# A change to a kernel

A Trainium2 kernel in Tile for eight cores. Each change is traced through the code before it is run; then its result is given, and at the end why.

## The inputs

From the reference program:

~~~python
kernel_name = 'mk_seq_preln_d1_jaxref_r8_9f2772'
_drawn_inputs = setup_float32
def setup_float32(seed: int=0):
    np.random.seed(seed)
    _w = jnp.asarray
    def _L0_attn_setup():
        import jax, jax.numpy as jnp
        import numpy as np
        NUM_HEADS = 1
        LN_EPS = 1e-05
        key = jax.random.key(0)
        ks = jax.random.split(key, 4)
        B, L, D = (8, 512, 128)
        x = jax.random.normal(ks[0], (B, L, D), dtype=jnp.float32)
        qkv_w = jax.random.normal(ks[1], (3 * D, D), dtype=jnp.float32) * np.float32(np.sqrt(1.0 / D))
        qkv_b = jnp.zeros((3 * D,), dtype=jnp.float32)
        proj_w = jax.random.normal(ks[2], (D, D), dtype=jnp.float32) * np.float32(np.sqrt(1.0 / D))
        proj_b = jnp.zeros((D,), dtype=jnp.float32)
        return {'x': x, 'norm_w': jnp.ones((D,), dtype=jnp.float32), 'norm_b': jnp.zeros((D,), dtype=jnp.float32), 'qkv_w': qkv_w, 'qkv_b': qkv_b, 'proj_w': proj_w, 'proj_b': proj_b}
    _L0_attn_in = _L0_attn_setup()
    def _L0_ffn_setup():
        import jax, jax.numpy as jnp
        import numpy as np
        E, D, F = (8, 128, 512)
        B, S = (4, 256)
        def _layernorm(x, g, b, eps=1e-05):
            mu = jnp.mean(x, axis=-1, keepdims=True)
            var = jnp.var(x, axis=-1, keepdims=True)
            return (x - mu) * jax.lax.rsqrt(var + eps) * g + b
        key = jax.random.key(0)
        ks = jax.random.split(key, 5)
        return {'input_features': jax.random.normal(ks[0], (B, S, D), jnp.float32), 'centroids': jax.random.normal(ks[1], (E, D), jnp.float32) * 0.1, 'ln_g': jnp.ones((E, D), jnp.float32), 'ln_b': jnp.zeros((E, D), jnp.float32), 'w1': jax.random.normal(ks[2], (E, F, D), jnp.float32) * (1.0 / np.sqrt(D).astype(np.float32)), 'b1': jnp.zeros((E, F), jnp.float32), 'w2': jax.random.normal(ks[3], (E, D, F), jnp.float32) * (1.0 / np.sqrt(F).astype(np.float32)), 'b2': jnp.zeros((E, D), jnp.float32)}
    _L0_ffn_in = _L0_ffn_setup()
    _d = {'L0_attn_x': _L0_attn_in['x'], 'L0_attn_norm_w': _L0_attn_in['norm_w'], 'L0_attn_norm_b': _L0_attn_in['norm_b'], 'L0_attn_qkv_w': _L0_attn_in['qkv_w'], 'L0_attn_qkv_b': _L0_attn_in['qkv_b'], 'L0_attn_proj_w': _L0_attn_in['proj_w'], 'L0_attn_proj_b': _L0_attn_in['proj_b'], 'L0_ffn_centroids': _L0_ffn_in['centroids'], 'L0_ffn_ln_g': _L0_ffn_in['ln_g'], 'L0_ffn_ln_b': _L0_ffn_in['ln_b'], 'L0_ffn_w1': _L0_ffn_in['w1'], 'L0_ffn_b1': _L0_ffn_in['b1'], 'L0_ffn_w2': _L0_ffn_in['w2'], 'L0_ffn_b2': _L0_ffn_in['b2']}
    _x0 = _d['L0_attn_x']
    _d['L0_attn_x'] = jax.random.normal(jax.random.fold_in(jax.random.key(0), 1), (16, 256, 128), dtype=_x0.dtype)
    del _x0
    return _d
def setup_float32(seed=0):
    import zlib
    import numpy as np
    out = dict(_drawn_inputs(seed))
    spreads = {'L0_attn_norm_w': (1.0, 0.2),
     'L0_attn_norm_b': (0.0, 0.1),
     'L0_attn_qkv_b': (0.0, 0.1),
     'L0_attn_proj_b': (0.0, 0.1),
     'L0_ffn_ln_g': (1.0, 0.2),
     'L0_ffn_ln_b': (0.0, 0.41),
     'L0_ffn_b1': (0.0, 0.422),
     'L0_ffn_b2': (0.0, 0.305)}
    factors = {}
    for name, (base, spread) in spreads.items():
        noise = np.random.default_rng([zlib.crc32(name.encode()), seed]).standard_normal(out[name].shape)
        drawn = base * np.exp(spread * noise) if base else spread * noise
        out[name] = jnp.asarray(drawn.astype(out[name].dtype))
    for name, factor in factors.items():
        out[name] = (out[name] * factor).astype(out[name].dtype)
    return out
def setup_inputs():
    return {k: jnp.asarray(v).astype(jnp.bfloat16) for k, v in setup_float32(0).items()}
~~~

## The kernel

This version passes the check below.

~~~python
import math
import concourse.bass as bass
from concourse import mybir
from concourse.libnrt import PhysicalAddress
from concourse.replica_groups import get_dma_mask_from_physical, logical_to_physical_core_id
FP32 = mybir.dt.float32
BF16 = mybir.dt.bfloat16
FP16 = mybir.dt.float16
I16 = mybir.dt.int16
I32 = mybir.dt.int32
ACTF = mybir.ActivationFunctionType
ALU = mybir.AluOpType
AX = mybir.AxisListType
EPS = 1e-5
CAP = 64
ALLAX = ("core_a", "core_b", "hbm")
def input_shard_spec():
    return {
        "L0_attn_x": (ALLAX, None, None),
        "L0_ffn_ln_g": (ALLAX, None),
        "L0_ffn_ln_b": (ALLAX, None),
        "L0_ffn_w1": (ALLAX, None, None),
        "L0_ffn_b1": (ALLAX, None),
        "L0_ffn_w2": (ALLAX, None, None),
    }
def bf16(v):
    m, e = math.frexp(v)
    return math.ldexp(round(m * 256), e - 8)
def kernel(tc, ins, outs):
    nc = tc.nc
    out = outs[0]
    groups = [list(range(8))]
    x = ins["L0_attn_x"]
    ET = mybir.EngineType
    with (
        tc.sbuf_pool(name="sb", bufs=1) as sb,
        tc.psum_pool(name="ps", bufs=7) as ps,
        tc.psum_pool(name="psd", bufs=1) as psd,
        tc.manual_schedule(engines={ET.PE, ET.Activation, ET.DVE, ET.Pool}),
    ):
        def T(shape, dt, name):
            return sb.tile(shape, dt, name=name)
        def PS(dt=FP32):
            n = 512 if dt == FP32 else 1024
            return ps.tile([128, n], dt, name="ps", tag="ps")
        mm = nc.tensor.matmul
        tr = nc.tensor.transpose
        V, A, G = nc.vector, nc.scalar, nc.gpsimd
        xb = T([128, 4, 128], BF16, "xb")
        nc.sync.dma_start(
            out=xb[:].rearrange("p (n j) d -> p n j d", j=2),
            in_=x[:, :, :].rearrange("n (p j) d -> p n j d", j=2),
        )
        warm = T([128, 1], FP32, "warm")
        V.memset(warm[:], 1.0)
        A.activation(out=warm[:], in_=warm[:], func=ACTF.Exp)
        wqkv = T([128, 3, 128], BF16, "wqkv")
        A.dma_start(out=wqkv[:], in_=ins["L0_attn_qkv_w"][:, :].rearrange("(c p) d -> p c d", p=128))
        def zeros(eng, t):
            eng.memset(t.bitcast(FP32), 0.0)
        def col(name, src, eng):
            t = T([128, 1], BF16, name)
            eng.dma_start(out=t[:], in_=src.rearrange("(p o) -> p o", o=1))
            return t
        def row0(name, src, n, eng):
            t = T([128, n], BF16, name)
            zeros(V, t[:])
            eng.dma_start(out=t[0:1, :], in_=src)
            return t
        nwc = col("nwc", ins["L0_attn_norm_w"][:], nc.sync)
        w1s = T([128, 4, 128], BF16, "w1s")
        A.dma_start(out=w1s[:], in_=ins["L0_ffn_w1"][0, :, :].rearrange("(p c) d -> p c d", c=4))
        nbc = col("nbc", ins["L0_attn_norm_b"][:], nc.sync)
        bqp = row0("bqp", ins["L0_attn_qkv_b"][:].rearrange("(o f) -> o f", o=1), 384, nc.sync)
        b1p = row0("b1p", ins["L0_ffn_b1"][:, :], 512, nc.sync)
        c8 = T([128, 128], BF16, "c8")
        zeros(V, c8[:])
        nc.sync.dma_start(out=c8[0:8, :], in_=ins["L0_ffn_centroids"][:, :])
        wp = T([128, 128], BF16, "wp")
        nc.sync.dma_start(out=wp[:], in_=ins["L0_attn_proj_w"][:, :])
        pbc = col("pbc", ins["L0_attn_proj_b"][:], nc.sync)
        w2s = T([128, 512], BF16, "w2s")
        nc.sync.dma_start(out=w2s[:], in_=ins["L0_ffn_w2"][0, :, :])
        b2q = T([128, 4, 128], BF16, "b2q")
        zeros(V, b2q[:])
        for i in range(4):
            nc.sync.dma_start(out=b2q[8 * i:8 * i + 8, i, :], in_=ins["L0_ffn_b2"][:, :])
        b2p = T([128, 1024], BF16, "b2p")
        ohT = T([128, 128], BF16, "ohT")
        ohs = T([128, 128], BF16, "ohs")
        ident = T([128, 128], BF16, "ident")
        zeros(G, ident[:])
        G.affine_select(out=ident[:], in_=ident[:], compare_op=ALU.not_equal, fill=1.0, base=0,
                        pattern=[[-1, 128]], channel_multiplier=1)
        idm = T([128, 128], FP16, "idm")
        zeros(G, idm[:])
        G.affine_select(out=idm[:], in_=idm[:], compare_op=ALU.not_equal, fill=1.0, base=-1,
                        pattern=[[-1, 128]], channel_multiplier=1)
        G.memset(idm[0:1, 0:127], -1.0)
        gc = col("gc", ins["L0_ffn_ln_g"][0, :], nc.gpsimd)
        lbc = col("lbc", ins["L0_ffn_ln_b"][0, :], nc.gpsimd)
        ones = T([128, 128], BF16, "ones")
        V.memset(ones[:], 1.0)
        e0 = T([128, 128], BF16, "e0")
        zeros(V, e0[:])
        V.memset(e0[0:1, :], 1.0)
        e127 = T([128, 128], BF16, "e127")
        zeros(V, e127[:])
        V.memset(e127[0:1, 127:128], 1.0)
        z = T([128, 4, 130], FP16, "z")
        V.memset(z[:, :, 128:129], 1.0)
        z2 = T([128, 4, 130], BF16, "z2")
        EPS2 = EPS * EPS / (1.0 + EPS)
        mcap = T([128, 1], FP32, "mcap")
        V.memset(mcap[:], -float(CAP))
        epc = T([128, 1], BF16, "epc")
        root = (128 * EPS2) ** 0.5
        hi = bf16(root)
        V.memset(epc[:], 0.0)
        V.memset(epc[0:1, :], hi)
        V.memset(epc[32:33, :], bf16(root - hi))
        ex = T([128, 4, 1], FP32, "ex")
        V.memset(ex[:], -0.5)
        exh = T([128, 4, 1], FP32, "exh")
        V.memset(exh[:], 0.5)
        bpt = T([128, 128], FP16, "bpt")
        zeros(V, bpt[:])
        icm = T([128, 137], FP16, "icm")
        V.memset(icm[:, 136:137], 1.0 / 128)
        id16 = T([128, 128], FP16, "id16")
        utri = T([128, 128], BF16, "utri")
        off = T([128, 32], BF16, "off")
        iop = T([128, 4], FP32, "iop")
        iot = T([128, 8 * CAP], I16, "iot")
        G.iota(iot[:], pattern=[[1, 8 * CAP]], base=0, channel_multiplier=0)
        scr = psd.tile([128, 512], FP32, name="scr", tag="scr")
        def keep_busy(k):
            for _ in range(k):
                mm(scr[:, 0:128], ident[:], ident[:], start=True, stop=True)
        def power(out, in0, eps, exponent, name, eng=G):
            t = T(list(in0.shape), FP32, name)
            eng.tensor_scalar(out=t[:], in0=in0, scalar1=eps, scalar2=None, op0=ALU.add)
            G.tensor_tensor(out=out, in0=t[:], in1=exponent, op=ALU.pow)
        keep_busy(20)
        st = T([128, 4, 6], FP32, "st")
        mv = T([128, 4, 2], FP32, "mv")
        s12 = T([128, 4, 1], FP32, "s12")
        r12 = T([128, 4, 1], FP32, "r12")
        r1 = T([128, 4, 1], FP32, "r1")
        nwf = T([128, 2], FP32, "nwf")
        ba = T([128, 128], FP16, "ba")
        be = T([128, 128], BF16, "be")
        rho = T([128, 4, 1], FP32, "rho")
        def half(n):
            return slice(2 * n, 2 * n + 2)
        def norm(i):
            V.tensor_scalar(out=z[:, i, 0:128], in0=xb[:, i, :], scalar1=mv[:, i, 0:1],
                            scalar2=r12[:, i, :], op0=ALU.subtract, op1=ALU.mult)
        def stats(i):
            V.bn_stats(out=st[:, i, :], in_=xb[:, i, :])
        def aggr(i):
            V.bn_aggr(out=mv[:, i, :], in_=st[:, i, :])
        def rstd(n):
            power(r12[:, half(n), :], mv[:, half(n), 1:2], EPS2, ex[:, half(n), :], f"vr{n}", V)
        stats(0)
        stats(1)
        aggr(0)
        aggr(1)
        V.tensor_copy(out=id16[:], in_=ident[:])
        rstd(0)
        stats(2)
        stats(3)
        V.tensor_copy(out=nwf[:, 0:1], in_=nwc[:])
        aggr(2)
        aggr(3)
        V.tensor_scalar(out=ba[:, 0:127], in0=idm[:, 0:127], scalar1=nwf[:, 0:1], scalar2=None, op0=ALU.mult)
        rstd(1)
        V.tensor_copy(out=ba[:, 127:128], in_=nbc[:])
        norm(0)
        norm(1)
        V.tensor_scalar(out=icm[:, 0:128], in0=id16[:], scalar1=-1.0 / 128, scalar2=None, op0=ALU.add)
        V.tensor_copy(out=nwf[:, 1:2], in_=gc[:])
        power(r1[:], mv[:, :, 1:2], EPS, ex[:], "v1", V)
        V.tensor_copy(out=be[:, 127:128], in_=lbc[:])
        V.tensor_scalar(out=be[:, 0:127], in0=idm[:, 0:127], scalar1=nwf[:, 1:2], scalar2=None, op0=ALU.mult)
        norm(2)
        norm(3)
        pt = PS(BF16)
        for c in range(3):
            tr(pt[:, c * 128:(c + 1) * 128], wqkv[:, c, :], ident[:])
        wT = T([128, 384], FP16, "wT")
        A.copy(out=wT[:], in_=pt[:, 0:384])
        keep_busy(3)
        pt1 = PS(BF16)
        for c in range(4):
            tr(pt1[:, c * 128:(c + 1) * 128], w1s[:, c, :], ident[:])
        w1T = T([128, 512], BF16, "w1T")
        pq = PS()
        mm(pq[:, 0:256], e127[:], bqp[:, 0:256], start=True, stop=False)
        mm(pq[:, 0:256], ba[:], wT[:, 0:256], start=False, stop=True)
        wqk = T([128, 256], FP16, "wqk")
        wv = T([128, 128], FP16, "wv")
        g = T([128, 2, 128], FP16, "g")
        t1 = T([128, 2, 128], FP16, "t1")
        nmx = T([128, 2], FP32, "nmx")
        pr = T([128, 2, 128], FP16, "pr")
        sm = T([128, 2], FP32, "sm")
        wsend = T([128, 2, 512], BF16, "wsend")
        dg = T([128, 4, 128], FP16, "dg")
        zT = T([128, 512], FP16, "zT")
        wpa = T([128, 138], FP16, "wpa")
        cb = T([128, 8], FP16, "cb")
        pg = [PS(), PS()]
        def gram(n):
            for j in range(2):
                zi = z[:, 2 * n + j, 1:129]
                mm(pg[n][:, 0:128], zi, zi, start=j == 0, stop=j == 1)
        def score(n):
            mm(pg[n][:, 256:384], wqk[:, 0:128], t1[:, n, :], start=True, stop=True)
        def neg_max(n):
            V.tensor_reduce(out=nmx[:, n:n + 1], in_=pg[n][:, 256:384], axis=AX.X, op=ALU.max, negate=True)
        def expo(n):
            A.activation(out=pr[:, n, :], in_=pg[n][:, 256:384], func=ACTF.Exp,
                         bias=nmx[:, n:n + 1], scale=1.0, accum_out=sm[:, n:n + 1])
        wall = [T([128, 8, 512], BF16, f"wall{k}") for k in range(2)]
        weights = tc.collective(replica_groups=groups, shared_outs=[w[:] for w in wall], sems=2)
        cw = weights.__enter__()
        incs = []
        def send_weights(k):
            incs.append(cw.remote_dma_broadcast_einops(wall[k][:], wsend[:, k, :], remote_sem=cw.sems[k],
                                                       repeat="R p f -> S p R f"))
        A.copy(out=wqk[:], in_=pq[:, 0:256])
        gram(0)
        A.activation(out=g[:, 0, :], in_=pg[0][:, 0:128], func=ACTF.Copy, scale=1.0 / 16)
        A.copy(out=w1T[:], in_=pt1[:, 0:512])
        pc = PS()
        mm(pc[:, 0:128], c8[:], ident[:], start=True, stop=True)
        ct = T([128, 8], FP16, "ct")
        pw1 = [PS(), PS()]
        for h in range(2):
            mm(pw1[h][:, 0:256], e127[:], b1p[:].rearrange("o (p c) -> o c p", c=4)[:, 2 * h:2 * h + 2, :],
               start=True, stop=False)
        mm(pg[0][:, 128:256], g[:, 0, :], wqk[:, 128:256], start=True, stop=True)
        gram(1)
        V.tensor_copy(out=ct[:], in_=pc[:, 0:8])
        A.copy(out=t1[:, 0, :], in_=pg[0][:, 128:256])
        V.reciprocal(out=s12[:], in_=r12[:])
        mm(pc[:, 128:136], icm[:, 0:128], ct[:], start=True, stop=True)
        V.tensor_scalar(out=g[:, 1, :], in0=pg[1][:, 0:128], scalar1=1.0 / 16, scalar2=None, op0=ALU.mult)
        score(0)
        for h in range(2):
            mm(pw1[h][:, 0:256], be[:], w1T[:, h * 256:(h + 1) * 256], start=False, stop=True)
        mm(pg[1][:, 128:256], g[:, 1, :], wqk[:, 128:256], start=True, stop=True)
        neg_max(0)
        V.tensor_copy(out=icm[:, 128:136], in_=pc[:, 128:136])
        A.copy(out=t1[:, 1, :], in_=pg[1][:, 128:256])
        V.tensor_copy(out=wsend[:, 0, 0:256], in_=pw1[0][:, 0:256])
        A.copy(out=wsend[:, 0, 256:512], in_=pw1[1][:, 0:256])
        send_weights(0)
        pp = PS()
        mm(pp[:, 0:137], wp[:], icm[:, 0:137], start=True, stop=True)
        mm(pp[:, 144:152], idm[:], icm[:, 128:136], start=True, stop=True)
        mm(pq[:, 256:384], bqp[:, 256:384], e127[:], start=True, stop=False)
        mm(pq[:, 256:384], wT[:, 256:384], ba[:], start=False, stop=True)
        score(1)
        V.scalar_tensor_tensor(out=rho[:], in0=r1[:], scalar=1.0, in1=s12[:], op0=ALU.add, op1=ALU.mult)
        expo(0)
        V.tensor_copy(out=wpa[:, 0:137], in_=pp[:, 0:137])
        neg_max(1)
        pz = PS(FP16)
        for i in range(4):
            tr(pz[:, i * 128:(i + 1) * 128], z[:, i, 1:129], id16[:])
        expo(1)
        V.tensor_copy(out=cb[:], in_=pp[:, 144:152])
        V.tensor_copy(out=bpt[:, 127:128], in_=pbc[:])
        A.copy(out=wv[:], in_=pq[:, 256:384])
        pt2 = PS(BF16)
        w2v = w2s[:].rearrange("d (p c) -> d c p", c=4)
        for c in range(4):
            tr(pt2[:, c * 128:(c + 1) * 128], w2v[:, c, :], ident[:])
        keep_busy(4)
        A.copy(out=zT[:], in_=pz[:, 0:512])
        wps = T([128, 2, 138], FP16, "wps")
        u = T([128, 2, 138], FP16, "u")
        m = T([128, 2, 138], FP16, "m")
        zc = T([128, 4, 8], FP32, "zc")
        pu = [PS(), PS()]
        def diag(i, eng):
            eng.tensor_scalar(out=dg[:, i, :], in0=id16[:], scalar1=rho[:, i, :], scalar2=None, op0=ALU.mult)
        for n in range(2):
            V.reciprocal(out=sm[:, n:n + 1], in_=sm[:, n:n + 1])
            V.tensor_scalar(out=wps[:, n, 0:137], in0=wpa[:, 0:137], scalar1=sm[:, n:n + 1], scalar2=None,
                            op0=ALU.mult)
            mm(pu[n][:, 0:137], pr[:, n, :], wps[:, n, 0:137], start=True, stop=True)
            keep_busy(2)
        po = [PS(), PS()]
        pov = [p[:].rearrange("p (j f) -> p j f", j=2) for p in po]
        def own(n):
            for j in range(2):
                mm(pov[n][:, j, 128:129], ones[:], epc[:], start=j == 0, stop=False)
            for j in range(2):
                mm(pov[n][:, j, 0:128], dg[:, 2 * n + j, :], z[:, 2 * n + j, 0:128], start=False, stop=False)
        diag(0, G)
        diag(1, G)
        V.tensor_copy(out=u[:, 0, 0:137], in_=pu[0][:, 0:137])
        for i in range(4):
            mm(pp[:, 160 + 8 * i:168 + 8 * i], zT[:, i * 128:(i + 1) * 128], cb[:], start=True, stop=True)
        A.copy(out=u[:, 1, 0:137], in_=pu[1][:, 0:137])
        A.copy(out=wsend[:, 1, 0:256], in_=pt2[:, 0:256])
        for n in range(2):
            mm(pu[n][:, 256:393], bpt[:], icm[:, 0:137], start=True, stop=False)
        for n in range(2):
            mm(pu[n][:, 256:393], wv[:], u[:, n, 0:137], start=False, stop=True)
            if n == 0:
                own(0)
        diag(2, V)
        diag(3, V)
        V.tensor_copy(out=m[:, 0, 0:137], in_=pu[0][:, 256:393])
        A.copy(out=m[:, 1, 0:137], in_=pu[1][:, 256:393])
        V.tensor_tensor(out=zc[:], in0=pp[:, 160:192].rearrange("p (i e) -> p i e", i=4),
                        in1=rho[:].to_broadcast([128, 4, 8]), op=ALU.mult)
        V.tensor_copy(out=wsend[:, 1, 256:512], in_=pt2[:, 256:512])
        G.affine_select(out=utri[:], in_=ones[:], compare_op=ALU.is_gt, fill=0.0, base=0,
                        pattern=[[1, 128]], channel_multiplier=-1)
        G.iota(off[:, 0:16].rearrange("p (j e) -> p j e", j=2), pattern=[[0, 2], [CAP, 8]], base=0,
               channel_multiplier=0, allow_small_or_imprecise_dtypes=True)
        G.iota(off[:, 16:32].rearrange("p (j k q) -> p j k q", j=2, q=2), pattern=[[0, 2], [2 * CAP, 4], [-CAP, 2]],
               base=CAP, channel_multiplier=0, allow_small_or_imprecise_dtypes=True)
        G.iota(iop[:], pattern=[[2 * CAP, 4]], base=0, channel_multiplier=1, allow_small_or_imprecise_dtypes=True)
        zeros(G, ohs[:])
        zeros(G, b2p[:])
        nc.sync.dma_start(out=b2p[127:128, :], in_=ins["L0_ffn_b2"][:, :].rearrange("(o e) d -> o (e d)", o=1))
        send_weights(1)
        for k in range(2):
            cw.wait_inc(cw.sems[k], incs[k], acquire=[wall[k][:]])
        weights.__exit__(None, None, None)
        own(1)
        pa = [PS(), PS()]
        pav = [p[:, 0:32].rearrange("p (j f) -> p j f", j=2) for p in pa]
        for n in range(2):
            for i in (2 * n, 2 * n + 1):
                mm(pav[n][:, i % 2, 0:9], zT[:, i * 128:(i + 1) * 128], m[:, n, 128:137], start=True, stop=True)
            for i in (2 * n, 2 * n + 1):
                mm(pov[n][:, i % 2, 0:128], zT[:, i * 128:(i + 1) * 128], m[:, n, 0:128], start=False, stop=i % 2 == 1)
        aff = T([128, 4, 8], FP32, "aff")
        mx = T([128, 4, 1], FP32, "mx")
        oh = T([128, 4, 8], BF16, "oh")
        sl = T([128, 4, 8], FP32, "sl")
        slot = T([128, 4, 1], FP32, "slot")
        slh = T([128, 4, 1], FP16, "slh")
        P = T([128, 4, 8 * CAP], BF16, "P")
        v2 = T([128, 4, 1], FP32, "v2")
        junk = T([128, 4, 130], BF16, "junk")
        m2 = T([128, 4, 1], FP32, "m2")
        sbc = T([128, 512], FP16, "sbc")
        cnt = T([128, 16], FP32, "cnt")
        for n in range(2):
            for i in (2 * n, 2 * n + 1):
                A.activation(out=junk[:, i, 0:129], in_=pov[n][:, i % 2, 0:129], func=ACTF.Square, scale=128 ** -0.5,
                             accum_out=v2[:, i, :])
            G.tensor_tensor(out=z2[:, half(n), 128:129], in0=v2[:, half(n), :], in1=exh[:, half(n), :], op=ALU.pow)
        for n in range(2):
            A.copy(out=z2[:, half(n), 0:128], in_=pov[n][:, :, 0:128])
        def r_aff(n):
            V.tensor_tensor(out=aff[:, half(n), :], in0=pav[n][:, :, 0:8], in1=zc[:, half(n), :], op=ALU.add)
        def r_max(n):
            V.tensor_reduce(out=mx[:, half(n), :], in_=aff[:, half(n), :], axis=AX.X, op=ALU.max)
        def r_hot(n):
            V.tensor_tensor(out=oh[:, half(n), :], in0=aff[:, half(n), :],
                            in1=mx[:, half(n), :].to_broadcast([128, 2, 8]), op=ALU.is_equal)
            mm(pa[n][:, 64:80], e0[:], off[:, 16 * n:16 * n + 16], start=True, stop=False)
            mm(pa[n][:, 64:80], utri[:], oh[:, half(n), :].rearrange("p i e -> p (i e)"), start=False, stop=False)
            mm(pa[n][:, 72:80], ones[:], oh[:, 2 * n, :], start=False, stop=True)
        def r_mean(n):
            V.tensor_tensor(out=m2[:, half(n), :], in0=pav[n][:, :, 8:9], in1=mv[:, half(n), 0:1], op=ALU.add)
        def r_slot(n):
            for i in (2 * n, 2 * n + 1):
                V.scalar_tensor_tensor(out=sl[:, i, :], in0=pa[n][:, 64 + 8 * (i % 2):72 + 8 * (i % 2)], scalar=1.0,
                                       in1=oh[:, i, :], op0=ALU.mult, op1=ALU.mult, accum_out=slot[:, i, :])
        def perm(i):
            V.tensor_scalar(out=P[:, i, :], in0=iot[:], scalar1=slot[:, i, :], scalar2=None, op0=ALU.is_equal)
        yf = T([128, 4, 128], FP32, "yf")
        A.copy(out=yf[:, half(0), :], in_=pov[0][:, :, 0:128])
        cm = T([128, 2], FP32, "cm")
        r_aff(0)
        r_max(0)
        keep_busy(6)
        r_hot(0)
        r_aff(1)
        r_max(1)
        r_slot(0)
        keep_busy(3)
        r_hot(1)
        perm(0)
        ohv = oh[:].rearrange("p (n j) e -> p n j e", j=2)
        pk = pa[0][:, 96:112].rearrange("p (n e) -> p n e", n=2)
        mm(pk, ones[:], ohv[:, :, 0, :], start=True, stop=False)
        mm(pk, ones[:], ohv[:, :, 1, :], start=False, stop=True)
        perm(1)
        r_slot(1)
        A.copy(out=slh[:], in_=slot[:])
        A.copy(out=yf[:, half(1), :], in_=pov[1][:, :, 0:128])
        perm(2)
        perm(3)
        V.tensor_tensor(out=ohs[:, 0:32].rearrange("p (i e) -> p i e", i=4), in0=oh[:],
                        in1=z2[:, :, 128:129].to_broadcast([128, 4, 8]), op=ALU.mult)
        r_mean(0)
        r_mean(1)
        keep_busy(6)
        r2 = T([128, 4, 1], FP32, "r2")
        al = T([128, 4, 1], FP32, "al")
        r2p = T([128, 4, 1], FP32, "r2p")
        vs = T([128, 4, 1], FP32, "vs")
        power(r2[:], v2[:], EPS - EPS2, ex[:], "vr2", V)
        G.tensor_tensor(out=al[:], in0=mx[:], in1=r2[:], op=ALU.mult)
        G.tensor_scalar(out=r2p[:], in0=r2[:], scalar1=1.0, scalar2=None, op0=ALU.add)
        zgs = T([128, 8, 128], BF16, "zgs")
        zgv = zgs[:].rearrange("p (k q) (h s) -> p k q h s", q=2, h=2)
        pgz = [PS(), PS(), PS()]
        pb = PS()
        gv = [p[:].rearrange("p (k q s) -> p k q s", k=4, q=2) for p in pgz]
        for i in range(2):
            mm(pgz[0][:], z2[:, i, 1:129], P[:, i, :], start=i == 0, stop=i == 1)
        for i in range(4):
            mm(pb[:, i * 128:(i + 1) * 128], slh[:, i, :].to_broadcast([128, 128]), id16[:], start=True, stop=True)
        for i in range(2, 4):
            for h in range(2):
                mm(pgz[1 + h][:, 0:256], z2[:, i, 1:129],
                   P[:, i, :].rearrange("p (k q s) -> p k q s", k=4, q=2)[:, :, 1 - h, :], start=i == 2, stop=i == 3)
            if i == 2:
                ptb = PS(BF16)
                tr(ptb[:, 0:128], ohs[:], ident[:])
        for q in range(2):
            A.copy(out=zgv[:, :, q, q, :], in_=gv[0][:, :, q, :])
        A.copy(out=ohT[:], in_=ptb[:, 0:128])
        V.tensor_copy(out=sbc[:], in_=pb[:])
        for k in (0, 2):
            V.tensor_copy(out=zgv[:, k:k + 2, 0, 1, :],
                          in_=pgz[1][:, k * 64:k * 64 + 128].rearrange("p (k s) -> p k s", k=2))
        A.copy(out=zgv[:, :, 1, 0, :], in_=pgz[2][:, 0:256].rearrange("p (k s) -> p k s", k=4))
        PT = T([128, 4, 512], BF16, "PT")
        def ptile(k):
            V.tensor_scalar(out=PT[:, k, :], in0=sbc[:], scalar1=iop[:, k:k + 1], scalar2=None, op0=ALU.is_equal)
        base = T([128, 4, 128], FP32, "base")
        flag = T([128, 1], I32, "flag")
        res = []
        for k in range(4):
            res.append(T([128, 4, 256], BF16, f"res{k}"))
            zeros(G, res[k][:, 1 - k % 2:4, :])
        hT = T([128, 8, 512], BF16, "hT")
        ys = T([128, 4, 2, 128], BF16, "ys")
        py = [None] * 8
        pf = [None] * 2
        ph1 = {}
        def up_part(e, n):
            if e not in ph1:
                ph1[e] = PS()
            h = (n + e) % 2
            for c in range(4):
                mm(ph1[e][:, c * 128 + h * CAP:c * 128 + (h + 1) * CAP], wall[0][:, e, c * 128:(c + 1) * 128],
                   zgs[:, e, h * CAP:(h + 1) * CAP], start=True, stop=True)
        def up(e):
            if e in ph1:
                ph = ph1[e]
                up_part(e, 1)
            else:
                ph = PS()
                for c in range(4):
                    mm(ph[:, c * 128:(c + 1) * 128], wall[0][:, e, c * 128:(c + 1) * 128], zgs[:, e, :],
                       start=True, stop=True)
            if e == 7:
                A.activation(out=hT[:, e, 0:256], in_=ph[:, 0:256], func=ACTF.Relu)
                V.tensor_scalar(out=hT[:, e, 256:512], in0=ph[:, 256:512], scalar1=0.0, scalar2=None, op0=ALU.max)
            elif e % 2 == 0:
                A.activation(out=hT[:, e, :], in_=ph[:], func=ACTF.Relu)
            else:
                V.tensor_scalar(out=hT[:, e, :], in0=ph[:], scalar1=0.0, scalar2=None, op0=ALU.max)
        def down(e):
            py[e] = PS()
            o = py[e][:, 0:128]
            for c in range(4):
                mm(o, hT[:, e, c * 128:(c + 1) * 128], wall[1][:, e, c * 128:(c + 1) * 128], start=c == 0, stop=c == 3)
        def yevac(k):
            lo, hi = slice(0, CAP), slice(CAP, 128)
            A.copy(out=ys[lo, k, 0, :], in_=py[2 * k][lo, 0:128])
            V.tensor_copy(out=ys[hi, k, 0, :], in_=py[2 * k + 1][hi, 0:128])
            A.copy(out=ys[hi, k, 1, :], in_=py[2 * k][hi, 0:128])
            V.tensor_copy(out=ys[lo, k, 1, :], in_=py[2 * k + 1][lo, 0:128])
        def scatter(k, n):
            for j in range(2):
                i = 2 * n + j
                mm(pf[n][:, j * 128:(j + 1) * 128], PT[:, k, i * 128:(i + 1) * 128], ys[:, k, n, :],
                   start=False, stop=(k == 3 and j == 1))
        for i in range(4):
            G.tensor_scalar(out=base[:, i, :], in0=yf[:, i, :], scalar1=r2p[:, i, :], scalar2=m2[:, i, :],
                            op0=ALU.mult, op1=ALU.add)
        lo, hi = slice(0, CAP), slice(CAP, 128)
        def gate():
            A.activation(out=al[:], in_=al[:], func=ACTF.Exp, scale=-1.0)
            G.tensor_scalar(out=al[:], in0=al[:], scalar1=1.0, scalar2=None, op0=ALU.add)
            G.tensor_tensor(out=vs[:], in0=al[:], in1=v2[:], op=ALU.mult)
            G.tensor_tensor(out=vs[:], in0=al[:], in1=vs[:], op=ALU.mult)
            G.tensor_tensor(out=al[:], in0=vs[:], in1=ex[:], op=ALU.pow)
        for e in (0, 2, 1):
            up_part(e, 0)
        up(0)
        up(1)
        up(2)
        pf[0], pf[1] = psd.tile([128, 512], FP32, name="pf0", tag="scr"), PS()
        for i in range(4):
            mm(pf[i // 2][:, i % 2 * 128:(i % 2 + 1) * 128], ohT[:], b2q[:, i, :], start=i % 2 == 0, stop=False)
        up(3)
        ptile(0)
        up(4)
        down(0)
        down(1)
        yevac(0)
        gate()
        A.activation(out=cnt[:], in_=pa[0][:, 96:112], func=ACTF.Identity, accum_out=cm[:, 1:2])
        A.activation(out=cnt[:], in_=pa[0][:, 96:112], func=ACTF.Relu, bias=mcap[:], accum_out=cm[:, 0:1])
        ptile(1)
        up(5)
        down(2)
        up(6)
        down(3)
        scatter(0, 0)
        yevac(1)
        V.scalar_tensor_tensor(out=flag[:], in0=cm[:, 1:2], scalar=-512.0, in1=cm[:, 0:1], op0=ALU.add, op1=ALU.add)
        ptile(2)
        ptile(3)
        up(7)
        down(4)
        scatter(0, 1)
        down(5)
        scatter(1, 0)
        yevac(2)
        many = nc.values_load(flag[0:1, 0:1], engines=(ET.PE, ET.Activation, ET.DVE))
        down(6)
        down(7)
        scatter(1, 1)
        scatter(2, 0)
        scatter(2, 1)
        A.copy(out=ys[lo, 3, 0, :], in_=py[6][lo, 0:128])
        A.copy(out=ys[hi, 3, 1, :], in_=py[6][hi, 0:128])
        V.tensor_copy(out=ys[hi, 3, 0, :], in_=py[7][hi, 0:128])
        scatter(3, 0)
        A.copy(out=ys[lo, 3, 1, :], in_=py[7][lo, 0:128])
        scatter(3, 1)
        z2T = T([128, 512], BF16, "z2T")
        hd = T([128, 4, 512], BF16, "hd")
        wgt = T([128, 8], FP32, "wgt")
        ohd = T([128, 4, 8], FP32, "ohd")
        with tc.If(many > 0):
            V.tensor_scalar(out=wgt[:], in0=off[:, 0:8], scalar1=-1.0, scalar2=8.0 * CAP, op0=ALU.mult, op1=ALU.add)
            for i in range(4):
                V.tensor_tensor(out=ohd[:, i, :], in0=oh[:, i, :], in1=wgt[:], op=ALU.mult)
            V.tensor_reduce(out=mx[:], in_=ohd[:], axis=AX.X, op=ALU.max)
            V.tensor_tensor(out=ohd[:], in0=ohd[:], in1=mx[:].to_broadcast([128, 4, 8]), op=ALU.is_equal)
            V.tensor_tensor(out=ohd[:], in0=ohd[:], in1=al[:].to_broadcast([128, 4, 8]), op=ALU.mult)
            V.memset(al[:], 0.0)
            pT = PS(BF16)
            for i in range(4):
                tr(pT[:, i * 128:(i + 1) * 128], z2[:, i, 1:129], ident[:])
            A.copy(out=z2T[:], in_=pT[:, 0:512])
            ph = [PS(), PS()]
            pd = PS()
            for e in range(8):
                for c in range(4):
                    mm(ph[c % 2][:], wall[0][:, e, c * 128:(c + 1) * 128], z2T[:], start=True, stop=True)
                    A.activation(out=hd[:, c, :], in_=ph[c % 2][:], func=ACTF.Relu)
                for i in range(4):
                    tok = slice(i * 128, (i + 1) * 128)
                    mm(pd[:, tok], z2T[:, tok], b2p[:, e * 128:(e + 1) * 128], start=True, stop=False)
                    for c in range(4):
                        mm(pd[:, tok], hd[:, c, tok], wall[1][:, e, c * 128:(c + 1) * 128], start=False, stop=c == 3)
                for i in range(4):
                    V.scalar_tensor_tensor(out=base[:, i, :], in0=pd[:, i * 128:(i + 1) * 128],
                                           scalar=ohd[:, i, e:e + 1], in1=base[:, i, :], op0=ALU.mult, op1=ALU.add)
        fin = [T([128, 2, 128], BF16, f"fin{n}") for n in range(2)]
        for i in range(4):
            V.scalar_tensor_tensor(out=fin[i // 2][:, i % 2, :], in0=pf[i // 2][:, i % 2 * 128:(i % 2 + 1) * 128],
                                   scalar=al[:, i, :], in1=base[:, i, :], op0=ALU.mult, op1=ALU.add)
        ov = out[:, :, :].rearrange("(r n) (p j) d -> p r n (j d)", r=8, j=2)
        src = [fin[n][:].rearrange("p i d -> p (i d)") for n in range(2)]
        with tc.collective(replica_groups=groups, shared_outs=[r[:] for r in res], sems=4) as cc2:
            send_to_rank0(tc, cc2, res, src)
        for n in range(2):
            nc.scalar.dma_start(out=ov[:, 0, n, :], in_=src[n])
            nc.sync.dma_start(out=ov[:, 1:4, n, :], in_=res[2 * n][:, 1:4, :])
            nc.sync.dma_start(out=ov[:, 4:8, n, :], in_=res[2 * n + 1][:])
def send_to_rank0(tc, cc, res, src):
    for arm in tc.SwitchCoreId([mybir.EngineType.Pool], n=128):
        rank = arm.logical % 8
        first = arm.logical - rank
        node = getattr(arm, "node_id_4", 0)
        p0 = logical_to_physical_core_id(first, node)
        if rank == 0:
            total = [0, 0]
            for r in range(1, 8):
                pr = logical_to_physical_core_id(first + r, node)
                total[r // 4] += bin(get_dma_mask_from_physical(pr, p0)).count("1")
            cc.wait_entry_barrier(synchronizes=[r[:] for r in res])
            for k in range(4):
                cc.wait_inc(cc.sems[k], total[k % 2], acquire=[res[k][:]])
        else:
            mask = get_dma_mask_from_physical(arm.pa.phys, p0)
            pa = PhysicalAddress.from_phys(p0)
            for n in range(2):
                k = 2 * n + rank // 4
                cc.remote_dma(res[k][:, rank % 4, :], src[n], remote_sem=cc.sems[k], pid=pa.pnc, routing_id=pa.rid,
                              dma_engine_mask=mask)
~~~

## The check

Each version is built for the chip and then run in the instruction-level simulator with its race detector on. The run must end, and the outputs must be finite and agree with the reference within bounds. A version can fail by a data race, a semaphore race, a deadlock, NaN or inf, wrong values, a read of memory that it has not written, or a refusal by the build. The simulator fills memory that was never written with NaN and refuses most reads of bytes that still belong to an earlier tile. Tile gives a tile its slot at its first write; tiles of one tag take their slots in the order in which the code first writes them, while other ready work may be reordered; a deadlock over slots is found when the kernel is built.

## Change 1, to the kernel above

~~~diff
--- before.py
+++ after.py
@@ -133,6 +133,10 @@
         iop = T([128, 4], FP32, "iop")
         iot = T([128, 8 * CAP], I16, "iot")
         G.iota(iot[:], pattern=[[1, 8 * CAP]], base=0, channel_multiplier=0)
+        res = [T([128, 4, 256], BF16, f"res{k}") for k in range(4)]
+        def clear(k):
+            zeros(G, res[k][:, 1 - k % 2:4, :])
+        clear(0)
         scr = psd.tile([128, 512], FP32, name="scr", tag="scr")
         def keep_busy(k):
             for _ in range(k):
@@ -256,6 +260,7 @@
         A.copy(out=t1[:, 1, :], in_=pg[1][:, 128:256])
         V.tensor_copy(out=wsend[:, 0, 0:256], in_=pw1[0][:, 0:256])
         A.copy(out=wsend[:, 0, 256:512], in_=pw1[1][:, 0:256])
+        clear(3)
         send_weights(0)
         pp = PS()
         mm(pp[:, 0:137], wp[:], icm[:, 0:137], start=True, stop=True)
@@ -293,6 +298,9 @@
                             op0=ALU.mult)
             mm(pu[n][:, 0:137], pr[:, n, :], wps[:, n, 0:137], start=True, stop=True)
             keep_busy(2)
+        pm = [PS(), PS()]
+        for n in range(2):
+            mm(pm[n][:, 0:137], bpt[:], icm[:, 0:137], start=True, stop=False)
         po = [PS(), PS()]
         pov = [p[:].rearrange("p (j f) -> p j f", j=2) for p in po]
         def own(n):
@@ -307,16 +315,13 @@
             mm(pp[:, 160 + 8 * i:168 + 8 * i], zT[:, i * 128:(i + 1) * 128], cb[:], start=True, stop=True)
         A.copy(out=u[:, 1, 0:137], in_=pu[1][:, 0:137])
         A.copy(out=wsend[:, 1, 0:256], in_=pt2[:, 0:256])
-        for n in range(2):
-            mm(pu[n][:, 256:393], bpt[:], icm[:, 0:137], start=True, stop=False)
-        for n in range(2):
-            mm(pu[n][:, 256:393], wv[:], u[:, n, 0:137], start=False, stop=True)
-            if n == 0:
-                own(0)
         diag(2, V)
         diag(3, V)
-        V.tensor_copy(out=m[:, 0, 0:137], in_=pu[0][:, 256:393])
-        A.copy(out=m[:, 1, 0:137], in_=pu[1][:, 256:393])
+        for n in range(2):
+            mm(pm[n][:, 0:137], wv[:], u[:, n, 0:137], start=False, stop=True)
+            own(n)
+        V.tensor_copy(out=m[:, 0, 0:137], in_=pm[0][:, 0:137])
+        A.copy(out=m[:, 1, 0:137], in_=pm[1][:, 0:137])
         V.tensor_tensor(out=zc[:], in0=pp[:, 160:192].rearrange("p (i e) -> p i e", i=4),
                         in1=rho[:].to_broadcast([128, 4, 8]), op=ALU.mult)
         V.tensor_copy(out=wsend[:, 1, 256:512], in_=pt2[:, 256:512])
@@ -329,12 +334,13 @@
         G.iota(iop[:], pattern=[[2 * CAP, 4]], base=0, channel_multiplier=1, allow_small_or_imprecise_dtypes=True)
         zeros(G, ohs[:])
         zeros(G, b2p[:])
+        clear(1)
+        clear(2)
         nc.sync.dma_start(out=b2p[127:128, :], in_=ins["L0_ffn_b2"][:, :].rearrange("(o e) d -> o (e d)", o=1))
         send_weights(1)
         for k in range(2):
             cw.wait_inc(cw.sems[k], incs[k], acquire=[wall[k][:]])
         weights.__exit__(None, None, None)
-        own(1)
         pa = [PS(), PS()]
         pav = [p[:, 0:32].rearrange("p (j f) -> p j f", j=2) for p in pa]
         for n in range(2):
@@ -443,10 +449,6 @@
             V.tensor_scalar(out=PT[:, k, :], in0=sbc[:], scalar1=iop[:, k:k + 1], scalar2=None, op0=ALU.is_equal)
         base = T([128, 4, 128], FP32, "base")
         flag = T([128, 1], I32, "flag")
-        res = []
-        for k in range(4):
-            res.append(T([128, 4, 256], BF16, f"res{k}"))
-            zeros(G, res[k][:, 1 - k % 2:4, :])
         hT = T([128, 8, 512], BF16, "hT")
         ys = T([128, 4, 2, 128], BF16, "ys")
         py = [None] * 8
@@ -491,9 +493,6 @@
                 i = 2 * n + j
                 mm(pf[n][:, j * 128:(j + 1) * 128], PT[:, k, i * 128:(i + 1) * 128], ys[:, k, n, :],
                    start=False, stop=(k == 3 and j == 1))
-        for i in range(4):
-            G.tensor_scalar(out=base[:, i, :], in0=yf[:, i, :], scalar1=r2p[:, i, :], scalar2=m2[:, i, :],
-                            op0=ALU.mult, op1=ALU.add)
         lo, hi = slice(0, CAP), slice(CAP, 128)
         def gate():
             A.activation(out=al[:], in_=al[:], func=ACTF.Exp, scale=-1.0)
@@ -504,6 +503,10 @@
         for e in (0, 2, 1):
             up_part(e, 0)
         up(0)
+        gate()
+        for i in range(4):
+            G.tensor_scalar(out=base[:, i, :], in0=yf[:, i, :], scalar1=r2p[:, i, :], scalar2=m2[:, i, :],
+                            op0=ALU.mult, op1=ALU.add)
         up(1)
         up(2)
         pf[0], pf[1] = psd.tile([128, 512], FP32, name="pf0", tag="scr"), PS()
@@ -515,7 +518,6 @@
         down(0)
         down(1)
         yevac(0)
-        gate()
         A.activation(out=cnt[:], in_=pa[0][:, 96:112], func=ACTF.Identity, accum_out=cm[:, 1:2])
         A.activation(out=cnt[:], in_=pa[0][:, 96:112], func=ACTF.Relu, bias=mcap[:], accum_out=cm[:, 0:1])
         ptile(1)
@@ -527,13 +529,13 @@
         yevac(1)
         V.scalar_tensor_tensor(out=flag[:], in0=cm[:, 1:2], scalar=-512.0, in1=cm[:, 0:1], op0=ALU.add, op1=ALU.add)
         ptile(2)
-        ptile(3)
         up(7)
         down(4)
         scatter(0, 1)
         down(5)
         scatter(1, 0)
         yevac(2)
+        ptile(3)
         many = nc.values_load(flag[0:1, 0:1], engines=(ET.PE, ET.Activation, ET.DVE))
         down(6)
         down(7)
~~~

### Trace

1. Hunks in diff order.
 - Hunk 1: `res` (four [128,4,256] BF16 tiles, names res0..res3) and `clear(k)` are made after `iot`; `clear(0)` on Pool.
 - Hunk 2: `clear(3)` on Pool before `send_weights(0)`.
 - Hunk 3: new PSUM tiles `pm[0]`, `pm[1]`, tag "ps"; the bias matmuls write `pm[n][:, 0:137]`.
 - Hunk 4: removes the two matmul groups in `pu[n][:, 256:393]`; the `wv` matmuls go to `pm`, after `diag(2)`/`diag(3)`; `own(n)` runs for both n; the `m` copies read `pm`.
 - Hunk 5: `clear(1)`, `clear(2)` after `zeros(G, b2p[:])`; the later `own(1)` is removed.
 - Hunk 6: the old `res` block is removed.
 - Hunks 7, 8, 9: the `base` loop and `gate()` move to just after `up(0)`, with gate before base.
 - Hunk 10: `ptile(3)` moves behind `yevac(2)`.

2. `res`: are the cleared bytes still the ones read? `zeros(G, res[k][:, 1 - k % 2:4, :])` gives rows 1:4 for k=0 and 2, rows 0:4 for k=1 and 3. The calls are clear(0), clear(3), clear(1), clear(2), so each k occurs once. The last DMAs read `res[2 * n][:, 1:4, :]` and `res[2 * n + 1][:]`, exactly these rows. `zeros`, `T` and `G` are defined before `clear`. Each bitcast slice has an even element count per row. Pool may write SBUF. Four tiles of 2 KiB per partition existed before under the same names in a bufs=1 pool, so space is unchanged.

3. Could a remote write land in `res` and then be overwritten by a memset? The remote writes are in `send_to_rank0`, inside `tc.collective(... shared_outs=[r[:] for r in res], sems=4)`, opened at the very end. Every clear is now earlier in the Pool program than before, and the collective still names all four tiles as shared outputs, so its entry depends on those writes as it did. Between the clears and cc2 nothing else touches `res`; the `weights` collective shares only `wall`. Rank 0 receives into `res[k][:, rank % 4, :]` for ranks 1..7: k=0 rows 1..3, k=1 rows 0..3, all inside cleared rows. The semaphores and `total[k % 2]` are untouched.

4. Does a clear stall Pool in front of a collective? A memset of fresh tiles has no wait on another engine. `clear(3)` precedes `send_weights(0)`, which waits for `wsend[:, 0]` from V and A; those copies come from `pw1`, whose matmuls do not wait on Pool work behind that point. `clear(1)` and `clear(2)` delay `send_weights(1)`, equally on all cores. No cycle.

5. PSUM slots of tag "ps", 7 banks. First-write order: pt, pt1, pq, pg0, pc, pw1[0], pw1[1], pg1, pp, pz, pt2, pu0, pu1, pm0, pm1, po0, po1, pa0, pa1. Do the two extra tiles overfill it?
 - At pm0: pq ended with `A.copy(out=wv...)`, pg0 and pg1 with the two `expo`, pz with `A.copy(out=zT...)`, all coded earlier. Still held: pp (until `zc`), pt2 (until the second half of `wsend[:, 1]`), pu0, pu1: 4. pm0 makes 5, pm1 makes 6.
 - At po0 (inside `own(0)`): the u copies of pu0 (V) and pu1 (A) are already coded. Even if neither had finished, po0 is the 7th.
 - At po1 (inside `own(1)`): an eighth if nothing were released, so it may wait for pu0 or pu1. pu0's last read is now `V.tensor_copy(out=u[:, 0, 0:137], ...)`; pu1's is `A.copy(out=u[:, 1, 0:137], ...)`. Both need only pu matmuls earlier on PE. The preceding PE matmuls on pm consume u anyway.
 - At pa0, pa1: po0 and po1 stay; pm0, pm1, pp and pt2 are released by the `m`, `zc` and `wsend` copies, coded before. All of these depend on PE work already issued.
 No slot wait points forward. After that the list of tiles and their last readers is unchanged: pa0 still ends at the two `cnt` activations, po at the `yf` copies.

6. Is accumulation in pm right? `mm(pm[n][:, 0:137], bpt[:], icm[:, 0:137], start=True, stop=False)` then `mm(pm[n][:, 0:137], wv[:], u[:, n, 0:137], start=False, stop=True)`. Each pm tile has its own bank, and the Trainium skill says a starting matmul clears written-bits over the whole 2 KiB bank, so the matmuls between them (pp columns, po) cannot disturb pm. The width of 137 matches `m[:, n, 0:137]`. Operands: `bpt[:, 127:128]` and `icm[:, 128:136]` are written on V before this, column 136 by memset, columns 0:128 by `V.tensor_scalar`. `wv` is copied before. Formerly each group started in a bank holding the finished pu result; that sharing is now gone.

7. `own(1)` early: are its operands written? It reads `dg[:, 2]` and `dg[:, 3]`, written by `diag(2, V)` and `diag(3, V)`, now coded before the loop and after the u0 copy. V does not wait there on PE's own(1). `z`, `ones` and `epc` are old. `own(0)` reads dg 0 and 1 from Pool, queued after `send_weights(0)`. Pool reaches them without needing a PE result of later code. Pool's later `wait_inc` stands behind them.
 For po[1], `own` starts with start=True at j=0 on column 128 and leaves the group open; the j=1 column, and both 0:128 ranges, find cleared bits and overwrite. Later `mm(pov[n][:, i % 2, 0:128], zT..., start=False, ...)` adds. No other start falls in that bank between: pa tiles have other banks, and `keep_busy` writes `scr`.

8. m copies: V reads pm0 and A reads pm1, after the second matmuls. PE's own(1) writes po1, not pm. Bank collisions between engines need the same bank; distinct live tiles never share one.

9. `gate()` after `up(0)`: does it read finished values? It reads `al = mx * r2` (Pool, coded earlier), `v2` (A squares) and `ex` (memset). Chain: A Exp, then Pool +1, two multiplies, pow. The next readers of `al` are in the If and `fin`. The old and new positions have no `al` access between them. `mx` is overwritten only in the If. A's Exp waits for V's `power(r2...)` and Pool's multiply, both queued earlier and free of later PE work. PE's `up(1)` and onward need A only for later hT evacuations, so no cycle.

10. `base` after gate: it reads `yf` (A copies), `r2p` (Pool) and `m2` (V `r_mean`), all coded well before, and operands are SBUF only, legal for Pool. Its readers, the If block and `fin`, are later. Pool waits on A's Exp before base, and A's Exp does not depend on base.

11. `ptile(3)`: does a read precede it? `PT[:, 3]` is read only by `scatter(3, 0)` and `scatter(3, 1)`, coded after. On V it follows `yevac(2)`, whose V copies need `down(5)`. PE issues `down(4)`, `scatter(0,1)`, `down(5)` and `scatter(1,0)`, none needing PT 3; scatter(1,0) needs ptile(1). `up(7)`'s V half comes before it and is not delayed. `sbc` and `iop` remain unmodified.

12. Weighing: only order and bank placement change; the arithmetic is the same. The riskiest new access is po1's first write under seven banks with pm added; `A.copy(out=u[:, 1, 0:137], in_=pu[1][:, 0:137])` together with the u0 copy, both coded before it, releases banks without any forward dependence. The early `res` clears are closed by the cc2 collective still naming `res`. The forecast is a pass.

Verdict before the run: it passes the check (chance of passing: 93 in 100).

### Result

The version passed the check.

## Why change 1 passed

A near version read memory that it had not written, or went out of bounds:

~~~text
concourse.bass_interp.WorkerFailure: Worker process crashed during simulation: 2 (exit code 1), 5 (exit code 1), 7 (exit code 1)
Worker 2 raised RuntimeError: Attempt to read data for sbuf tensor dg_278 (id: 68) accessed memory that's uninitialized
(The other workers' errors are in this exception's `raised`, and on stderr.)
~~~

From that version to this one:

~~~diff
--- before.py
+++ after.py
@@ -316,9 +316,9 @@
         A.copy(out=u[:, 1, 0:137], in_=pu[1][:, 0:137])
         A.copy(out=wsend[:, 1, 0:256], in_=pt2[:, 0:256])
+        diag(2, V)
+        diag(3, V)
         for n in range(2):
             mm(pm[n][:, 0:137], wv[:], u[:, n, 0:137], start=False, stop=True)
             own(n)
-        diag(2, V)
-        diag(3, V)
         V.tensor_copy(out=m[:, 0, 0:137], in_=pm[0][:, 0:137])
         A.copy(out=m[:, 1, 0:137], in_=pm[1][:, 0:137])
~~~

The easiest place to break was the early `own(1)`. Its matmul `mm(pov[n][:, j, 0:128], dg[:, 2 * n + j, :], ...)` reads `dg[:, 2, :]` and `dg[:, 3, :]`, and only `diag(2, V)` and `diag(3, V)` write those. Before the change, `own(1)` stood after `weights.__exit__`, far behind both calls. The change moves it into the loop right after the `pm` matmul, and the lines `diag(2, V)` / `diag(3, V)` standing ahead of that loop keep it right: a dependency on a write exists only if the write is traced before the read.

The near version differs in exactly this: the two `diag` calls follow the loop. Its run stops with "Attempt to read data for sbuf tensor dg_278 ... accessed memory that's uninitialized". The message does not name the instruction; `own` alone reads `dg`, and `diag(0, G)` and `diag(1, G)` stand ahead of the loop in both versions, so the reader can only be `own(1)`, on `dg[:, 2, :]` or `dg[:, 3, :]`. The deciding rule, that unwritten memory may as a rule not be read, comes from the stated check and the message.

The other moves keep their order too: `res` is cleared before cc2 names it in `shared_outs`, and `ptile(3)` stands before `scatter(3, 0)`.

On a chip. No chip run of this version is shown, and a pass in the simulator leaves that open.

The trace in hindsight. The forecast was right. Step 7 decided it: it asks who writes `dg[:, 2]` and `dg[:, 3]` and answers with the `diag` lines "now coded before the loop".

The trace has false words in step 7: "Pool's later `wait_inc` stands behind them". By default `cw.wait_inc` executes nothing and holds no engine; this core's later accesses to `wall` wait. Step 9 is too narrow in "need A only for later hT evacuations": `scatter` also reads the `ys` that A copies in `yevac`; and of `power(r2...)` only the add runs on V, while the pow runs on Pool. No cycle follows from either. Step 5's order agrees with the code, and its count of 4 held, then 5, 6, 7 stands.

The pass settles the doubt over `po1`'s slot, which is a matter of the build, and the doubt over the early clears, this one in the simulator only.

To carry over. When a consumer such as `own(1)` is moved earlier, check that the writer of every operand slice it reads, here `diag(2, V)` and `diag(3, V)`, is still traced before it.
